# A change to a kernel

A Trainium2 kernel in raw Bass. Each change is traced through the code before it is run; then its result is given, and at the end why.

## The inputs

From the reference program:

~~~python
kernel_name = 'mk_conv_preact_d4_conv_nchw32_r4_824ed0'
~~~

The reference program's inputs, by name, type and shape:

~~~text
x: float32 [16, 32, 64, 64]
L0_conv_weights_r: float32 [4, 32, 32, 8, 16]
L0_conv_weights_i: float32 [4, 32, 32, 8, 16]
L1_conv_gain: float32 [1, 6]
L2_conv_weight: float32 [32, 32, 5, 5]
L3_conv_weights: float32 [32, 32, 64, 64]
~~~

## The kernel

This version passes the check below. Parts that the changes do not touch are left out, as marked.

~~~python
from contextlib import ExitStack
import numpy as np
import concourse.bass as bass
from concourse import mybir
F32 = mybir.dt.float32
F16 = mybir.dt.float16
I32 = mybir.dt.int32
ALU = mybir.AluOpType
ACT = mybir.ActivationFunctionType
AX = mybir.AxisListType
B, C, N = 16, 32, 64
P = 128
Q = B * C // P
IB = P // C
PIX = N * N
CH = 512
NCH = PIX // CH
ROWS = CH // N
SLOT = N // 2
# ... lines 20 to 27 left out
PS = 8
NB = 6
KS = 5
HN = N // 2
# ... lines 32 to 34 left out
START = 32
# ... lines 36 to 42 left out
    def two(m, k=2):
# ... lines 44 to 66 left out
    for half in range(2):
# ... lines 68 to 122 left out
class Program:
    def __init__(self, nc, ctx, ins, out):
        self.nc, self.ins, self.out, self.names = nc, ins, out, set()
        self.ctx = ctx
        self.X = self.sb(ctx, "X", [P, Q, PIX])
        self.ident = self.sb(ctx, "ident", [P, P])
# ... lines 129 to 131 left out
        self.st = self.sb(ctx, "st", [P, Q, 2])
# ... lines 133 to 135 left out
        self.rstd = self.sb(ctx, "rstd", [P, Q])
        self.shift = self.sb(ctx, "shift", [P, Q])
        self.eps = self.sb(ctx, "eps", [P, 2])
        self.banks = ctx.enter_context(nc.psum_tensor("bank", [P, 8, CH], F32))
# ... lines 140 to 145 left out
    def sb(self, ctx, name, shape, dt=F32):
        return ctx.enter_context(self.nc.sbuf_tensor(name, shape, dt))
    def sem(self, name):
        assert name not in self.names
        self.names.add(name)
        return self.ctx.enter_context(self.nc.semaphore(name))
# ... lines 152 to 154 left out
    def chunk_stats(self, dve, q, c, step):
        dve.sem_inc(self.pace, 1)
        dve.bn_stats(self.bn[:, c, :], self.X[:, q, c * CH:(c + 1) * CH]).then_inc(step, 1)
    def group_stats(self, dve, q, step):
        at = (NCH + 2) * q
        dve.wait_ge(step, at + NCH)
        dve.sem_inc(self.pace, 1)
        dve.bn_aggr(self.mv[:], self.bn[:].rearrange("p a b -> p (a b)")).then_inc(step, 1)
        dve.wait_ge(step, at + NCH + 1)
        dve.tensor_copy(self.st[:, q, 0:1], self.mv[:, 0:1])
        dve.scalar_tensor_tensor(self.st[:, q, 1:2], self.mv[:, 0:1], self.mv[:, 0:1], self.mv[:, 1:2],
                                 ALU.mult, ALU.add).then_inc(step, 1)
        dve.wait_ge(step, at + NCH + 2)
    def stats_stage(self, name, loads=(), copies=()):
        summed, read, deviation, done = (self.sem(f"{name}_{x}") for x in ("sum", "var", "dev", "norm"))
# ... lines 170 to 202 left out
    def normalise(self, act, dst, q, c, ready, patches=False):
        to, of = dst[:, c * CH:(c + 1) * CH], self.X[:, q, c * CH:(c + 1) * CH]
        if patches:
            to = to.rearrange("p (a y x) -> p a y x", a=PS, x=PS)
            of = of.rearrange("p (y a x) -> p a y x", y=PS, x=PS)
        act.activation(to, of, ACT.Identity,
                       scale=self.rstd[:, bass.ds(q, 1)], bias=self.shift[:, bass.ds(q, 1)]).then_inc(ready, 1)
def kernel_spectra_stage(pr, loads, filt):
    nc, ps = pr.nc, pr.psum
# ... lines 212 to 215 left out
    turned, rows_read = pr.sem("ks_turned"), pr.sem("ks_rows_read")
    made, made_read = pr.sem("ks_made"), pr.sem("ks_made_read")
    stored, step, eps = pr.kf_stored, pr.sem("ks_step"), pr.sem("ks_eps")
    x_groups = pr.ins["x"].rearrange("(q b) c h w -> q (b c) (h w)", b=IB)
    with ExitStack() as ctx:
        spec = [pr.sb(ctx, f"ks_spec{p}", [P, QUADS, 2, IB, N]) for p in range(2)]
        src = [pr.sb(ctx, f"ks_src{p}", [P, C // 2, 2, P]) for p in range(2)]
        rows = [pr.sb(ctx, f"ks_rows{p}", [P, 2, 2 * SLOT, C]) for p in range(2)]
        fw = pr.sb(ctx, "ks_fw", [P, N])
        fh, fh0 = (pr.sb(ctx, f"ks_{n}", [P, 2, P]) for n in ("fh", "fh0"))
        with nc.Block() as block:
# ... lines 227 to 249 left out
            def _(pe):
# ... lines 251 to 261 left out
                def transform_columns(n, p, u):
# ... lines 263 to 266 left out
                    def product(f, m, j, part, slots, mats):
                        half, at = slice(j * N, (j + 1) * N), SLOT * part + 4 * f
                        to = (f % 2 * 2 + m) * P
# ... lines 270 to 272 left out
                    for f in (2 * u, 2 * u + 1):
                        for m, part, j in np.ndindex(2, 2, 2):
                            last = product(f, m, j, part, 4, fh)
                    if u == 0:
                        for m, part, j in np.ndindex(2, 2, 2):
                            last = product(0, m, j, part, 1, fh0)
# ... lines 279 to 342 left out
class Forward:
    AHEAD = 3
    RING = 4
    def __init__(self, pr, ctx, name, mats, slot_at, rows_by_act, normal_by):
        self.pr, self.slot_at = pr, slot_at
        self.S = len(slot_at)
# ... lines 349 to 354 left out
        self.at = {u: n for n, u in enumerate(self.units)}
        self.rows_by = ["act" if j in rows_by_act else "dve" for j in range(NCH)]
        self.normal_by = normal_by
        self.turned, self.turned_read, self.high, self.made, self.kept = (
            pr.sem(f"{name}_{n}") for n in ("turned", "turned_read", "high", "made", "kept"))
        self.ready = {e: pr.sem(f"{name}_ready_{e}") for e in ("act", "dve", "pool")}
        self.rows_read = {e: pr.sem(f"{name}_rows_read_{e}") for e in ("act", "dve")}
        self.src = pr.sb(ctx, f"{name}_src", [P, self.RING, CH])
        self.th, self.tl = (pr.sb(ctx, f"{name}_{n}", [P, self.RING, CH], F16) for n in ("th", "tl"))
        self.rows = [pr.sb(ctx, f"{name}_rows{p}", [P, N, 2, 4 * self.S]) for p in range(2)]
# ... lines 365 to 382 left out
    def products(self, pe):
        ps, width = self.pr.psum, self.fh.shape[-1]
# ... lines 385 to 388 left out
        def turn(n):
            kind, q, i = self.units[n]
            if n >= self.RING:
                pe.wait_ge(self.turned_read, n - self.RING + 1)
            if kind == 0:
                e = self.normal_by(q, i)
                pe.wait_ge(self.ready[e], self.normal_count(e, q, i))
                for k in range(4):
                    m = pe.transpose(ps[n % 4][:, k * P:(k + 1) * P],
                                     self.src[:, (NCH * q + i) % self.RING, k * P:(k + 1) * P], self.pr.ident[:])
            else:
                if i == 0:
                    for e in ("act", "dve"):
                        if e in self.rows_by:
                            pe.wait_ge(self.rows_read[e], self.rows_count(e, q, NCH - 1))
                for k in range(4):
                    m = pe.transpose(ps[n % 4][:, k * P:(k + 1) * P],
                                     self.rows[q % 2][:, :, :, self.slot_at[i][k]].rearrange("p h r -> p (h r)"),
                                     self.pr.ident[:])
            m.then_inc(self.turned, 1)
# ... lines 409 to 424 left out
        turned = 0
# ... lines 426 to 439 left out
    def normalise(self, eng, e, q, j):
        pr = self.pr
        if q >= Q or self.normal_by(q, j) != e:
            return
        self.wait_source_free(eng, q, j)
        to, of = self.src[:, (NCH * q + j) % self.RING], pr.X[:, q, j * CH:(j + 1) * CH]
        scale, shift = pr.rstd[:, q:q + 1], pr.shift[:, q:q + 1]
        if e == "act":
            m = eng.activation(to, of, ACT.Identity, scale=scale, bias=shift)
        else:
            m = eng.tensor_scalar(to, of, scale, shift, ALU.mult, ALU.add)
        m.then_inc(self.ready[e], 1)
    def high_parts(self, act, keep):
        ps, units = self.pr.psum, self.units
# ... lines 454 to 479 left out
        ps, units = self.pr.psum, self.units
# ... lines 481 to 500 left out
def l0_forward_stage(pr, filt, mats, xb, wb, w_loaded, xb_loaded, y):
    nc, ps = pr.nc, pr.psum
    negated, moved = pr.sem("f0_negated"), [pr.sem(f"f0_moved{g}") for g in range(2)]
    S = KT // 4
    with ExitStack() as ctx:
        def normal_by(q, j):
            return "dve" if j in ((0, 1) if q == 0 else (2,)) else "act" if j in ((2,) if q == 0 else (6,)) else "pool"
# ... lines 508 to 511 left out
        with nc.Block() as block:
            @block.sync
            def _(sp):
                for p in range(2):
                    sp.wait_ge(pr.kf_stored[p], START + 16 * (C // IB))
                for w in range(4):
                    for part, n in enumerate(("L0_conv_weights_r", "L0_conv_weights_i")):
                        to = (w % 2 * 2 + part) * C
                        sp.dma_start(wb[to:to + C, w // 2].rearrange("p o x y -> p (o x y)"),
                                     pr.ins[n][w].rearrange("i o x y -> i (o x y)")).then_inc(w_loaded, 16)
                for q in range(Q - 1):
# ... lines 523 to 529 left out
                    for w in range(4):
                        for part in range(2):
                            to = (w % 2 * 2 + part) * C
# ... lines 533 to 540 left out
            def last_group(eng, copy, blocks):
                eng.wait_ge(negated, S * Q)
                for w in blocks:
                    n = len(L0_BLOCKS[w])
                    for part in range(2):
                        to = (w % 2 * 2 + part) * C
# ... lines 547 to 581 left out
def l0_mix_stage(pr, filt, xb, wb, w_loaded, xb_loaded, y):
    nc, ps = pr.nc, pr.psum
# ... lines 584 to 587 left out
    with ExitStack() as ctx:
        scaled = pr.sb(ctx, "c2_scaled", [P, C, KS * KS])
        parts = [pr.sb(ctx, f"c2_part{i}", [P, C, KS * KS], F16) for i in range(2)]
        with nc.Block() as block:
            @block.tensor
            def _(pe):
                pe.wait_ge(w_loaded, 16 * 8)
                pe.wait_ge(xb_loaded, 16 * 8 * (Q - 1))
                for t in range(KT // 4):
                    for n in range(PAIR):
                        for w in range(4):
# ... lines 599 to 603 left out
                            last = pe.matmul(ps[m // 16][w * C:(w + 1) * C, m % 16 * 2 * B:(m % 16 + 1) * 2 * B],
# ... lines 605 to 634 left out
def inverse_stage(pr, name, y, slots, modes, mats, rows4, loads, copies):
    nc, ps = pr.nc, pr.psum
    K = P // 2 if 2 * modes <= P // 2 else P
    SG = slots // 4
    HG = N // rows4 // 4
    AHEAD = 3
    per = CH // (rows4 * N)
    staged, turned, turned_read = (pr.sem(f"{name}_{n}") for n in ("staged", "turned", "turned_read"))
    made, made_read, turned2, turned2_read = (pr.sem(f"{name}_{n}") for n in
                                              ("made", "made_read", "turned2", "turned2_read"))
    pixels, added, step, next_const = (pr.sem(f"{name}_{n}") for n in ("pixels", "added", "step", "next_const"))
    padded = pr.sem(f"{name}_padded")
    with ExitStack() as ctx:
        yq = pr.sb(ctx, f"{name}_yq", [P, SG, modes, 2, IB])
        cols = pr.sb(ctx, f"{name}_cols", [P, slots, IB, C])
        rows = pr.sb(ctx, f"{name}_rows", [P, N, slots, 2])
        tt = [pr.sb(ctx, f"{name}_tt{p}", [P, CH]) for p in range(4)]
        mh, mh0, mw = mats
        with nc.Block() as block:
# ... lines 654 to 675 left out
            def _(pe):
                pe.sem_inc(turned, START)
                with pe.Fori(0, Q) as q:
                    def turn(s):
                        pe.wait_ge(staged, SG * q + s + 1)
                        if s >= 4:
                            pe.wait_ge(turned_read, SG * q + s - 3)
                        pe.sem_inc(pr.pace, 1)
                        for b in range(IB):
                            m = pe.transpose(ps[s % 4][0:K, b * P:(b + 1) * P],
                                             yq[:, s].rearrange("p k r b -> p (k r) b")[:, :, b], pr.ident[:])
                        m.then_inc(turned, 1)
# ... lines 688 to 729 left out
            def _(dve):
# ... lines 731 to 733 left out
                with dve.Fori(0, Q) as q:
# ... lines 735 to 741 left out
                    dve.wait_ge(added, START + NCH * q + NCH)
# ... lines 743 to 745 left out
            def _(act):
                with act.Fori(0, Q) as q:
                    def copy_columns(s):
                        act.wait_ge(turned, START + SG * q + s + 1)
                        act.copy(cols[0:K, 4 * s:4 * s + 4].rearrange("p s b o -> p b s o"),
                                 ps[s % 4][0:K, :].rearrange("p (b s o) -> p b s o", b=IB, s=4)
                                 ).then_inc(turned_read, 1)
# ... lines 753 to 760 left out
                    for g in range(HG):
# ... lines 762 to 764 left out
                        act.copy(tt[g % 4][:], ps[g % 4][:]).then_inc(turned2_read, 1)
def l3_inverse_stage(pr, xm, mats):
    nc, ps = pr.nc, pr.psum
    SG = SLOT // 4
    turned, first, first_read, made, pixels, added, stored = (pr.sem(f"i3_{n}") for n in (
        "turned", "first", "first_read", "made", "pixels", "added", "stored"))
    turned_read, made_read = ([pr.sem(f"i3_{n}{e}") for e in range(2)] for n in ("turned_read", "made_read"))
# ... lines 772 to 775 left out
    with ExitStack() as ctx:
        cols = pr.sb(ctx, "i3_cols", [P, IB, C, Q, SLOT])
        t = xm[:].rearrange("p s k r b -> p (s k r b)").rearrange("p (r h m) -> p r h m", r=2, h=N)
        def wait_read(eng, sems, by, n):
            for e in range(2):
                if e in by[:n]:
                    eng.wait_ge(sems[e], by[:n].count(e))
        with nc.Block() as block:
            @block.sync
            def _(sp):
                for c in range(NCH):
                    for q in range(Q):
                        sp.wait_ge(added, Q * c + q + 1)
                        at = slice(c * CH, (c + 1) * CH)
                        sp.dma_start(out_groups[q][:, at], pr.X[:, q, at]).then_inc(stored, 16)
                sp.wait_ge(stored, 16 * NCH * Q)
            @block.tensor
            def _(pe):
                def turn(b):
                    for a in range(SG * b, SG * b + SG):
                        q, half = a % SG // 2, a % 2
                        if a >= 4:
                            wait_read(pe, turned_read, turned_by, a - 3)
                        for s in range(4):
                            m = pe.transpose(ps[a % 4][:, s * P:(s + 1) * P],
                                             xm[:, 4 * half + s, :, :, IB * q + b].rearrange("p k r -> p (k r)"),
                                             pr.ident[:])
                        m.then_inc(turned, 1)
                def first_slot(b):
                    wait_read(pe, turned_read, turned_by, SG * b + SG)
                    pe.matmul(ps[4 + b][:, 0:P], m0[:], cols[:, b, :, :, 0].rearrange("p o q -> p (o q)"),
                              start=True, stop=True).then_inc(first, 1)
                def columns(b):
                    pe.wait_ge(first_read, b + 1)
                    for k in range(SG * b, SG * b + SG):
                        if k < 4:
                            wait_read(pe, turned_read, turned_by, SLOT - 3 + k)
# ... lines 813 to 828 left out
                for c in range(NCH):
                    if c >= 2:
                        pe.wait_ge(added, Q * (c - 1))
# ... lines 832 to 838 left out
            def copy_turned(eng, copy, e, a):
                if turned_by[a] == e:
                    b, q, half = a // SG, a % SG // 2, a % 2
                    eng.wait_ge(turned, a + 1)
                    copy(cols[:, b, :, q, 16 * half:16 * half + 16].rearrange("p o (s k) -> p o s k", s=4),
                         ps[a % 4][:].rearrange("p (s k o) -> p o s k", s=4, k=4)).then_inc(turned_read[e], 1)
            def copy_made(eng, copy, e, k):
                if made_by[k] == e:
                    eng.wait_ge(made, k + 1)
# ... lines 848 to 850 left out
            def _(dve):
# ... lines 852 to 864 left out
                for c in range(NCH):
                    dve.wait_ge(pixels, c + 1)
                    for q in range(Q):
                        x = pr.X[:, q, c * CH:(c + 1) * CH]
                        dve.tensor_tensor(x, x, ps[4 * (c % 2) + q][:], ALU.add).then_inc(added, 1)
            @block.scalar
            def _(act):
                for a in range(SLOT):
                    copy_turned(act, act.copy, 1, a)
                for k in range(SLOT):
                    copy_made(act, act.copy, 1, k)
def l1_edge_stage(pr, means, tables, edge, mm):
    nc, ps = pr.nc, pr.psum
    window, meant = (pr.sem(f"e1_{n}") for n in ("window", "meant"))
    seq, root, picked, spread = (pr.sem(f"e1_{n}") for n in ("seq", "root", "picked", "spread"))
    zeroed = pr.sem("e1_zeroed")
    gained, mask, mats = (pr.sem(f"e1_{n}") for n in ("gained", "mask", "mats"))
    HALO = ROWS + 2
    with ExitStack() as ctx:
        wide, pick, spread_m, shift_m, shift_rows = means
        dft, same, band, high_mask = tables
        gain, mk, md = pr.sb(ctx, "e1_gain", [NB, 1]), pr.sb(ctx, "e1_mk", [P, 2]), pr.sb(ctx, "e1_md", [P, 2, P])
        wq = pr.sb(ctx, "e1_wq", [P, Q, 252])
        sh = pr.sb(ctx, "e1_sh", [P, 3])
        m = pr.sb(ctx, "e1_m", [P, HALO, N + 2])
        d = pr.sb(ctx, "e1_d", [P, HALO, N])
        v = pr.sb(ctx, "e1_v", [P, HALO, N])
        g1, g2 = pr.sb(ctx, "e1_g1", [P, ROWS, N]), pr.sb(ctx, "e1_g2", [P, ROWS, N])
        es = pr.sb(ctx, "e1_es", [P, PS])
# ... lines 894 to 899 stand in the diff
                sp.dma_start(gain[:], pr.ins["L1_conv_gain"].rearrange("a n -> n a")).then_inc(gained, 16)
            @block.scalar
# ... lines 902 to 907 stand in the diff
                order = [2 * g + k for k in range(2) for g in range(PS // 2)]
                def mean(q, s, to, of):
                    at = slice(s // 2 * 2 * B, (s // 2 + 1) * 2 * B)
                    first = 124 - s % 2 * B
                    return pe.matmul(to[at, :], wq[:, q, first:first + 2 * B], of, start=q == 0 and s in started,
                                     stop=False, skip_group_check=True)
                for q in range(Q):
                    pe.wait_ge(window, q + 1)
                    rows = pr.X[:, q, :].rearrange("p (h w) -> p h w", w=N)
                    started = (0, 2, 4, 6)
                    for s in order:
                        mean(q, s, ps[0], pr.X[:, q, s * CH:(s + 1) * CH])
                    started = (1, 2, 4, 6)
                    for s in order:
                        if s > 0:
                            mean(q, s, ps[1][:, 0:N], rows[:, ROWS * s - 1, :])
                    started = (0, 2, 4, 6)
                    for s in order:
                        if s < PS - 1:
                            last = mean(q, s, ps[6][:, 0:N], rows[:, ROWS * s + ROWS, :])
                for q in range(Q):
                    last = pe.matmul(ps[3][:, 0:1], shift_m[:, q * P:(q + 1) * P], pr.shift[:, q:q + 1],
                                     start=q == 0, stop=q == Q - 1)
                last.then_inc(meant, 1)
                pe.wait_ge(gained, 16)
                pe.matmul(ps[4][:, 0:1], band[:], gain[:], start=True, stop=True).then_inc(mask, 1)
                pe.wait_ge(mats, 4)
                pe.matmul(ps[5][:, 0:2 * P], dft[:], md[:].rearrange("p t n -> p (t n)"), start=True,
                          stop=True).then_inc(mask, 1)
                pe.wait_ge(seq, 11)
                for s in range(PS):
                    last = pe.matmul(ps[2][0:B, s * PS:(s + 1) * PS], pick[:, B * s:B * s + B], es[:],
                                     start=True, stop=True)
# ... lines 941 to 947 stand in the diff
            def _(dve):
                count = [0]
                def then(ins):
                    count[0] += 1
                    ins.then_inc(seq, 1)
                    dve.wait_ge(seq, count[0])
                for q in range(Q):
                    dve.tensor_scalar(wq[:, q], wide[:, 12 - IB * q:12 - IB * q + 252], pr.rstd[:, q:q + 1], None,
                                      ALU.mult).then_inc(window, 1)
# ... lines 957 to 959 left out
                dve.tensor_scalar(sh[:], shift_rows[:], ps[3][:, 0:1], None, ALU.mult).then_inc(zeroed, 1)
                dve.wait_ge(zeroed, 3)
                dve.tensor_scalar(m[:, 1:1 + ROWS, 1:1 + N], ps[0][:].rearrange("p (h w) -> p h w", w=N),
                                  sh[:, 0:1], None, ALU.add)
                dve.tensor_scalar(m[:, 0, 1:1 + N], ps[1][:, 0:N], sh[:, 1:2], None, ALU.add)
                then(dve.tensor_scalar(m[:, HALO - 1, 1:1 + N], ps[6][:, 0:N], sh[:, 2:3], None, ALU.add))
                dve.scalar_tensor_tensor(v[:], m[:, :, 1:1 + N], 2.0, m[:, :, 0:N], ALU.mult, ALU.add)
# ... lines 967 to 969 left out
                then(dve.tensor_tensor(v[:], v[:], m[:, :, 2:2 + N], ALU.add))
                dve.wait_ge(mats, 1)
                dve.tensor_tensor(mk[:, 1:2], mk[:, 0:1], high_mask[:], ALU.mult).then_inc(mats, 1)
                then(dve.scalar_tensor_tensor(g1[:], d[:, 1:1 + ROWS], 2.0, d[:, 0:ROWS], ALU.mult, ALU.add))
                then(dve.tensor_tensor(g1[:], g1[:], d[:, 2:2 + ROWS], ALU.add))
                dve.wait_ge(mats, 2)
                for t in range(2):
                    dve.tensor_scalar(md[:, t, :], dft[:], mk[:, t:t + 1], None, ALU.mult).then_inc(mats, 1)
                then(dve.tensor_tensor(g2[:], v[:, 2:2 + ROWS], v[:, 0:ROWS], ALU.subtract))
                then(dve.tensor_tensor(g2[:], g2[:], g2[:], ALU.mult))
                then(dve.tensor_tensor(g1[:], g1[:], g1[:], ALU.mult))
                then(dve.tensor_tensor(g2[:], g2[:], g1[:], ALU.add))
                then(dve.memset(lo[:], 0.0))
                dve.wait_ge(mask, 2)
                for t in range(2):
                    dve.tensor_tensor(mm[:, t, :], ps[5][:, t * P:(t + 1) * P], same[:], ALU.mult)
                dve.wait_ge(root, 1)
                then(dve.tensor_reduce(es[:], g1[:].rearrange("p y (c x) -> p c y x", x=PS), AX.XY, ALU.add))
                dve.wait_ge(picked, 1)
                then(dve.tensor_scalar(eb[:], ps[2][0:B, 0:N], 1.0 / (PS * PS), None, ALU.mult))
                then(dve.tensor_reduce(lo[:, 0:1], eb[:], AX.X, ALU.min))
                then(dve.tensor_scalar(eb[:], eb[:], lo[:, 0:1], None, ALU.subtract))
                then(dve.tensor_reduce(lo[:, 1:2], eb[:], AX.X, ALU.max))
                then(dve.tensor_scalar(lo[:, 2:3], lo[:, 1:2], 1e-6, None, ALU.add))
# ... lines 994 to 1082 stand in the diff
        self.raw = pr.sb(ctx, "c2_raw", [P, C, KS * KS])
        self.high, self.low = (pr.sb(ctx, f"c2_{n}", [P, 3, 3, 4, C], F16) for n in ("w_high", "w_low"))
        self.largest = pr.sb(ctx, "c2_largest", [P, 1])
        self.high_odd, self.low_odd = (pr.sb(ctx, f"c2_{n}", [P, 3, 3, 4, C], F16) for n in ("w_high_odd", "w_low_odd"))
        self.top = pr.sb(ctx, "c2_top", [1, 1])
        self.ones = pr.sb(ctx, "c2_ones", [1, P])
        self.power = pr.sb(ctx, "c2_power", [P, 4])
        self.loaded, self.found, self.spread = (pr.sem(f"c2_{n}") for n in (
# ... lines 1091 to 1099 left out
    def find_largest(self, dve):
        dve.wait_ge(self.loaded, 64)
        dve.tensor_reduce(self.largest[:], self.raw[:].rearrange("p o y -> p (o y)"), AX.X, ALU.max,
                          apply_absolute_value=True)
    def odd_copies(self):
        return [(to[a:a + 2 * C], of[2 * C - a:4 * C - a]) for a in (0, 2 * C)
                for to, of in ((self.high_odd, self.high), (self.low_odd, self.low))]
    def spread_largest(self, pe):
        bank = self.pr.psum[7]
        pe.transpose(bank[0:1, 0:P], self.largest[:], self.pr.ident[:]).then_inc(self.spread, 1)
        pe.wait_ge(self.found, 1)
        pe.matmul(bank[:, P:P + 1], self.ones[:], self.top[:], start=True, stop=True).then_inc(self.spread, 1)
        pe.wait_ge(self.found, 2)
    def find_power(self, dve):
        bank, power = self.pr.psum[7], self.power
        dve.wait_ge(self.spread, 1)
        dve.tensor_reduce(self.top[:], bank[0:1, 0:P], AX.X, ALU.max).then_inc(self.found, 1)
        dve.wait_ge(self.spread, 2)
# ... lines 1118 to 1125 left out
    def lay_out(self, dve, scaled, parts, seq):
        flat = "p o y -> p (o y)"
        dve.tensor_scalar(scaled[:].rearrange(flat), self.raw[:].rearrange(flat), self.power[:, 3:4], W_UP,
                          ALU.mult, ALU.mult).then_inc(seq, 1)
        dve.wait_ge(seq, 1)
        dve.tensor_copy(parts[0][:].rearrange(flat), scaled[:].rearrange(flat)).then_inc(seq, 1)
# ... lines 1132 to 1138 left out
        for to, of in zip((self.high, self.low), parts):
# ... lines 1140 to 1144 left out
def l2_stage(pr, filt):
    nc, ps = pr.nc, pr.psum
    ready, padded, high, low = ([pr.sem(f"c2_{n}{b}") for b in range(IB)] for n in ("ready", "padded", "high", "low"))
    conv, added, step, scales = (pr.sem(f"c2_{n}") for n in ("conv", "added", "step", "scales"))
# ... lines 1149 to 1151 left out
    with ExitStack() as ctx:
# ... lines 1153 to 1155 left out
        with nc.Block() as block:
# ... lines 1157 to 1163 left out
            def pad(eng, copy, q, b):
                eng.wait_ge(ready[b], 4 * q + 4)
                for p in range(4):
                    at, ry = slice(p * C, (p + 1) * C), row_parity(b, p)
                    I = R[at, b, 1 - ry:1 - ry + HN]
                    for to, of in ((slice(0, HP, HP - 1), slice(1, HP - 2, HP - 4)),) if p % 2 == 0 else (
                            (slice(HP - 2, HP - 1), slice(HP - 3, HP - 2)), (slice(HP - 1, HP), slice(1, 2))):
                        copy(I[:, :, to], I[:, :, of]).then_inc(padded[b], 1)
                eng.wait_ge(padded[b], PADS * q + 6)
                first, second = R[0:2 * C, b], R[2 * C:P, b]
                even, odd = (first, second) if b % 2 == 0 else (second, first)
                copy(even[:, 0:HP:HP - 1, :], even[:, 1:HP - 2:HP - 4, :]).then_inc(padded[b], 1)
                copy(odd[:, HP - 2, :], odd[:, HP - 3, :]).then_inc(padded[b], 1)
                copy(odd[:, HP - 1, :], odd[:, 1, :]).then_inc(padded[b], 1)
            def low_part(eng, q, b):
                eng.wait_ge(high[b], q + 1)
# ... lines 1180 to 1182 left out
            def _(act):
                act.wait_ge(scales, 1)
                def group(q, pads):
                    def normalise(b):
                        at = slice(b * C, (b + 1) * C)
                        act.wait_ge(low[b], START + q)
                        for p in range(4 if pads else 2):
                            to, of = parity(q, b, p)
                            act.activation(to, of, ACT.Identity, scale=nrm[at, 0, bass.ds(q, 1)],
                                           bias=nrm[at, 1, bass.ds(q, 1)]).then_inc(ready[b], 1)
# ... lines 1193 to 1209 left out
            def _(pool):
                for b in range(IB):
                    pool.sem_inc(low[b], START)
# ... lines 1213 to 1216 left out
            def _(pe):
                pr.keep_warm(pe, 26)
                for q in range(Q):
                    for n in range(TILES // 2):
                        pair, half = n % 2, n // 2
                        pe.wait_ge(added, START + 32 * q + 8 * n - 24)
# ... lines 1223 to 1246 left out
            def _(dve):
# ... lines 1248 to 1251 left out
                for b in range(IB):
                    at = slice(b * C, (b + 1) * C)
                    for p in range(2, 4):
                        to, of = parity(0, b, p)
# ... lines 1256 to 1259 left out
                with dve.Fori(0, Q) as q:
                    for n in range(TILES // 2):
                        half = n // 2
# ... lines 1263 to 1268 left out
                        for odd, oy, ox in np.ndindex(2, 2, 2):
# ... lines 1270 to 1274 left out
                            of = ps[2 * n + (oy + odd) % 2][o * C:(o + 1) * C, :]
# ... lines 1276 to 1281 left out
def l3_forward_stage(pr, mats, xm, kf0, loaded0):
    with ExitStack() as ctx:
        def normal_by(q, j):
            return "dve" if q == 0 and j < 2 else "act" if q == 0 and j == 2 else "pool"
# ... lines 1286 to 1311 left out
def l3_mix_stage(pr, xm, kf0, loaded):
    nc, ps = pr.nc, pr.psum
    PAIRS = SLOT // 8
    UNITS = 4
    H = N // 2
    staged, copied, mixed, mixed_read, fix, zeroed = (pr.sem(f"m3_{n}") for n in (
        "staged", "copied", "mixed", "mixed_read", "fix", "zeroed"))
    with ExitStack() as ctx:
# ... lines 1320 to 1331 left out
        with nc.Block() as block:
            @block.sync
            def _(sp):
                load_kernel_spectra(sp, pr, kf[1], 0, 1, loaded[1])
                with sp.Fori(1, PAIRS) as i:
                    for p in range(2):
                        sp.wait_ge(mixed, START + UNITS * i + 2 * p - 2)
# ... lines 1339 to 1343 left out
            def _(dve):
                def stage(i, l):
                    for j in range(2):
                        dve.tensor_copy(real(l, j, 0), spectrum(i, l, j, 0).rearrange("p k r b -> p k (r b)"))
                        for s2 in range(2):
                            of, to = spectrum(i, l, j, s2), imaginary(l, j, s2)
                            dve.tensor_copy(to[:, :, B:2 * B], of[:, :, 0, :])
                            last = dve.tensor_scalar(to[:, :, 0:B], of[:, :, 1, :], -1.0, None, ALU.mult)
                    return last
                for l in range(UNITS):
# ... lines 1354 to 1357 left out
                    last = stage(0, l)
                    if l < 2:
                        last.then_inc(fix, 1)
# ... lines 1361 to 1363 left out
                        last = dve.tensor_copy(imaginary(l, 0, 0)[:, 0, B:2 * B], xm[0:C, 0, H * l, 1, :])
                    last.then_inc(staged, 1)
                with dve.Fori(1, PAIRS) as i:
                    for l in range(UNITS):
                        dve.wait_ge(mixed, START + UNITS * i + l - 1)
                        stage(i, l).then_inc(staged, 1)
            @block.tensor
            def _(pe):
                pe.sem_inc(mixed, START)
                pr.keep_warm(pe, 16)
                pe.wait_ge(zeroed, 2)
                with pe.Fori(0, PAIRS) as i:
                    for l in range(UNITS):
                        p, half = l // 2, l % 2
                        if half == 0:
                            pe.wait_ge(loaded[p], 64 * i + 64)
                        pe.wait_ge(staged, UNITS * i + l + 1)
                        pe.wait_ge(copied, UNITS * i + l + 1)
                        pe.wait_ge(mixed_read, START + UNITS * i + l - 1)
                        pe.sem_inc(pr.pace, 1)
                        for m in range(H):
                            for j in range(2):
                                at = (2 * p + j) * C
                                last = pe.matmul(ps[4 * half + m // 8][at:at + C, m % 8 * N:(m % 8 + 1) * N],
# ... lines 1388 to 1390 left out
                        last.then_inc(mixed, 1)
            @block.scalar
            def _(act):
                act.sem_inc(mixed_read, START)
# ... lines 1395 to 1398 left out
                def read(i, l):
                    act.wait_ge(mixed, START + UNITS * i + l + 1)
                    p, half = l // 2, l % 2
# ... lines 1402 to 1413 left out
                with act.Fori(1, PAIRS) as i:
                    for l in range(UNITS):
                        act.wait_ge(mixed, START + UNITS * i + l - 1)
# ... lines 1417 to 1422 left out
def matrices(pr, ctx, shapes, dt=F32):
    tiles = [pr.sb(ctx, f"c_{n}", shape, dt) for n, shape in shapes]
    return tiles, [(t, n) for t, (n, _) in zip(tiles, shapes)]
def four_layers(nc, ins, out, stop=None):
    with ExitStack() as ctx:
        pr = Program(nc, ctx, ins, out)
# ... lines 1429 to 1431 left out
        with ExitStack() as first:
            filt = Filter5(pr, first)
            with ExitStack() as layer:
                fwd, fwd_loads = matrices(pr, layer, [("l0_fw", [P, 2, 4 * KT]), ("l0_fh", [P, 2, 2 * KX])], F16)
                inv, inv_loads = matrices(pr, layer, [("l0_ih", [P, P]), ("l0_iw", [P, 4 * N])])
                kernel_spectra_stage(pr, fwd_loads + inv_loads + last_loads, filt)
                pr.stats_stage("n0")
                y = pr.sb(layer, "l0_y", [P, KT // 4, P // 4, 2, B])
                with ExitStack() as inner:
                    w_loaded, xb_loaded = pr.sem("l0_weights"), pr.sem("l0_xb_loaded")
                    xb = pr.sb(inner, "l0_xb", [P, 2, Q, KT, K2, 2, IB])
                    wb = pr.sb(inner, "l0_wb", [P, 2, C, K2, KT])
                    l0_forward_stage(pr, filt, (*fwd, None), xb, wb, w_loaded, xb_loaded, y)
                    l0_mix_stage(pr, filt, xb, wb, w_loaded, xb_loaded, y)
                tables, table_loads = matrices(pr, layer, [("l1_dft", [P, P]), ("l1_same", [P, P]),
                                                           ("l1_band", [NB, P]), ("l1_high", [P, 1])])
                means, mean_loads = matrices(pr, layer, [("l1_mean", [P, 264]), ("l1_pick", [P, P]),
                                                         ("l1_spread", [B, Q * P]), ("l1_shift", [P, Q * P]),
                                                         ("l1_rows", [P, 3])])
# ... lines 1451 to 1457 stand in the diff
                l1_filter_stage(pr, mm, edge)
            if stop == 1: return dump(pr)
            pr.stats_stage("n2")
            l2_stage(pr, filt)
        if stop == 2: return dump(pr)
        with ExitStack() as layer:
            xm = pr.sb(layer, "xm", [P, SLOT // 4, N, 2, B])
            with ExitStack() as inner:
                kf0 = pr.sb(inner, "m3_kf0", [P, 2, C, N])
                loaded = [pr.sem(f"m3_load{p}") for p in range(2)]
# ... lines 1468 to 1471 left out
def dump(pr):
    s = pr.sem("dump")
    with pr.nc.Block() as block:
        @block.sync
        def _(sp):
            og = pr.out.rearrange("(q b) c h w -> q (b c) (h w)", b=IB)
            for q in range(Q):
                sp.dma_start(og[q], pr.X[:, q, :]).then_inc(s, 16)
# ... lines 1480 to 1493 left out
~~~

## The check

Each version is built for the chip and then run in the instruction-level simulator with its race detector on. The run must end, and the outputs must be finite and agree with the reference within bounds. A version can fail by a data race, a semaphore race, a deadlock, NaN or inf, wrong values, a read of memory that it has not written, or a refusal by the build. The simulator fills memory that was never written with NaN and refuses most reads of bytes that still belong to an earlier tile.

## Change 1, to the kernel above

~~~diff
--- before.py
+++ after.py
@@ -894,6 +894,10 @@
         eb = pr.sb(ctx, "e1_eb", [B, N])
         lo = pr.sb(ctx, "e1_lo", [B, 4])
         sq_eps = pr.sb(ctx, "e1_eps", [P, 1])
+        def widen(copy, q):
+            of = ps[3 + 4 * (q // 2)][:, q * N:(q + 1) * N].rearrange("p (s c) -> p s c", c=PS)
+            return copy(edge[:, q].rearrange("p s (c x) -> p s c x", x=PS),
+                        of.unsqueeze(3).broadcast_to([P, PS, PS, PS]))
         with nc.Block() as block:
             @block.sync
             def _(sp):
@@ -902,6 +906,9 @@
             def _(act):
                 act.wait_ge(seq, 10)
                 act.activation(g1[:], g2[:], ACT.Sqrt, bias=sq_eps[:, 0:1]).then_inc(root, 1)
+                act.wait_ge(spread, 1)
+                for q in range(Q // 2):
+                    widen(act.copy, q)
             @block.tensor
             def _(pe):
                 pr.keep_warm(pe, 16)
@@ -941,7 +948,7 @@
                 last.then_inc(picked, 1)
                 pe.wait_ge(seq, 18)
                 for q in range(Q):
-                    last = pe.matmul(ps[3][:, q * N:(q + 1) * N], spread_m[:, q * P:(q + 1) * P], eb[:],
+                    last = pe.matmul(ps[3 + 4 * (q // 2)][:, q * N:(q + 1) * N], spread_m[:, q * P:(q + 1) * P], eb[:],
                                      start=True, stop=True)
                 last.then_inc(spread, 1)
             @block.vector
@@ -994,89 +1001,150 @@
                 then(dve.reciprocal(lo[:, 3:4], lo[:, 2:3]))
                 then(dve.tensor_scalar(eb[:], eb[:], lo[:, 3:4], 0.5, ALU.mult, ALU.mult))
                 dve.wait_ge(spread, 1)
-                dve.tensor_copy(edge[:].rearrange("p q n -> p (q n)"), ps[3][:, 0:Q * N])
+                for q in range(Q // 2, Q):
+                    widen(dve.tensor_copy, q)
 def l1_filter_stage(pr, mm, edge):
     nc, ps = pr.nc, pr.psum
-    ready, turned = pr.sem("p1_ready"), pr.sem("p1_turned")
-    turned_read, filtered, added, scaled = (pr.sem(f"p1_{n}") for n in ("turned_read", "filtered", "added", "scaled"))
-    finished, step = pr.sem("p1_finished"), pr.sem("p1_step")
+    UNITS, AHEAD, RING = NCH * Q, 3, 3
+    ready = {e: pr.sem(f"p1_ready_{e}") for e in ("act", "dve", "pool")}
+    squared = {e: pr.sem(f"p1_squared_{e}") for e in ("act", "dve")}
+    turned, turned_read, filtered = (pr.sem(f"p1_{n}") for n in ("turned", "turned_read", "filtered"))
+    scaled, finished, added, summed = (pr.sem(f"p1_{n}") for n in ("scaled", "finished", "added", "summed"))
+    def normal_by(n):
+        return {1: "dve", 2: "pool"}.get(n, "act") if n < AHEAD else "pool" if n % NCH in (2, 6) else "act"
+    def square_by(n):
+        return "dve" if n % NCH in (1, 3, 5) else "act"
+    def count(by, e, n):
+        return sum(by(m) == e for m in range(n))
     with ExitStack() as ctx:
-        src = pr.sb(ctx, "p1_src", [P, PIX])
+        src = pr.sb(ctx, "p1_src", [P, NCH, CH])
         tt = [pr.sb(ctx, f"p1_tt{p}", [P, CH]) for p in range(2)]
-        tmp = [pr.sb(ctx, f"p1_tmp{p}", [P, PS, PS * PS]) for p in range(2)]
+        tmp = [pr.sb(ctx, f"p1_tmp{p}", [P, 2 * PS, HN]) for p in range(RING)]
+        waste = {e: pr.sb(ctx, f"p1_waste_{e}", [P, 2 * PS, HN]) for e in squared}
+        sums = pr.sb(ctx, "p1_sums", [P, Q, 2, NCH])
+        def block_of(n):
+            q, j = divmod(n, NCH)
+            rows, half = divmod(j, 2)
+            return pr.X[:, q, :].rearrange("p (s y x) -> p s y x", s=4, x=N)[:, rows, :, HN * half:HN * half + HN]
+        def result(n, t):
+            two = pr.banks[:, 2 + 2 * (n % RING):4 + 2 * (n % RING)]
+            return two.rearrange("p h (y t x) -> p t (h y) x", t=2, x=HN)[:, t]
+        def normalise(eng, e, n):
+            if n >= UNITS or normal_by(n) != e:
+                return
+            q, j = divmod(n, NCH)
+            if q:
+                eng.wait_ge(turned, n - NCH + 1)
+            to = src[:, j].rearrange("p (k y x) -> p k y x", k=4, x=PS)
+            of = block_of(n).rearrange("p y (k x) -> p k y x", x=PS)
+            scale, shift = pr.rstd[:, q:q + 1], pr.shift[:, q:q + 1]
+            if e == "act":
+                m = eng.activation(to, of, ACT.Identity, scale=scale, bias=shift)
+            else:
+                m = eng.tensor_scalar(to, of, scale, shift, ALU.mult, ALU.add)
+            m.then_inc(ready[e], 1)
         with nc.Block() as block:
             @block.tensor
             def _(pe):
-                pe.sem_inc(turned, START)
+                def turn(n):
+                    e = normal_by(n)
+                    pe.wait_ge(ready[e], count(normal_by, e, n + 1))
+                    if n >= 2:
+                        pe.wait_ge(turned_read, n - 1)
+                    for k in range(4):
+                        m = pe.transpose(ps[n % 2][:, k * P:(k + 1) * P], src[:, n % NCH, k * P:(k + 1) * P],
+                                         pr.ident[:])
+                    m.then_inc(turned, 1)
                 pr.keep_warm(pe, 6)
-                with pe.Fori(0, Q) as q:
-                    def turn(j):
-                        pe.wait_ge(ready, NCH * q + j + 1)
-                        if j >= 2:
-                            pe.wait_ge(turned_read, NCH * q + j - 1)
-                        for k in range(4):
-                            m = pe.transpose(ps[j % 2][:, k * P:(k + 1) * P],
-                                             src[:, (4 * j + k) * P:(4 * j + k + 1) * P], pr.ident[:])
-                        m.then_inc(turned, 1)
-                    turn(0)
-                    for j in range(NCH):
-                        if j + 1 < NCH:
-                            turn(j + 1)
-                        pe.wait_ge(turned_read, NCH * q + j + 1)
-                        if j == 0:
-                            pe.wait_ge(added, START + NCH * q)
-                        if j >= 2:
-                            pe.wait_ge(added, START + NCH * q + j - 1)
-                        for k in range(4):
-                            for h in range(2):
-                                at = slice(h * PS * PS, (h + 1) * PS * PS)
-                                m = pe.matmul(ps[2 + 2 * (j % 2) + h][:, k * P:(k + 1) * P],
-                                              tt[j % 2][at, k * P:(k + 1) * P], mm[at, :, at], start=True, stop=True)
-                        m.then_inc(filtered, 1)
+                turn(0)
+                for n in range(UNITS):
+                    if n + 1 < UNITS:
+                        turn(n + 1)
+                    pe.wait_ge(turned_read, n + 1)
+                    if n >= RING:
+                        pe.wait_ge(added, n - RING + 1)
+                    for k in range(4):
+                        for h in range(2):
+                            at = slice(h * PS * PS, (h + 1) * PS * PS)
+                            to = ps[2 + 2 * (n % RING) + h][:].rearrange("p (y t k x) -> p k t y x", t=2, k=4, x=PS)
+                            m = pe.matmul(to[:, k], tt[n % 2][at, k * P:(k + 1) * P], mm[at, :, at],
+                                          start=True, stop=True)
+                    m.then_inc(filtered, 1)
             @block.scalar
             def _(act):
-                with act.Fori(0, Q) as q:
-                    act.wait_ge(turned, START + NCH * q)
-                    for j in range(3):
-                        pr.normalise(act, src, q, j, ready, True)
-                    for j in range(NCH):
-                        act.wait_ge(turned, START + NCH * q + j + 1)
-                        if j >= 2:
-                            act.wait_ge(filtered, NCH * q + j - 1)
-                        act.copy(tt[j % 2][:], ps[j % 2][:]).then_inc(turned_read, 1)
-                        if j + 3 < NCH:
-                            pr.normalise(act, src, q, j + 3, ready, True)
+                def square(n):
+                    if square_by(n) == "act":
+                        q, j = divmod(n, NCH)
+                        act.wait_ge(added, n + 1)
+                        if count(square_by, "act", n):
+                            act.wait_ge(squared["act"], count(square_by, "act", n))
+                        act.activation(waste["act"][:], block_of(n), ACT.Square, scale=1.0 / N,
+                                       accum_out=sums[:, q, 1, j:j + 1]).then_inc(squared["act"], 1)
+                for n in range(AHEAD):
+                    normalise(act, "act", n)
+                for n in range(UNITS):
+                    act.wait_ge(turned, n + 1)
+                    if n >= 2:
+                        act.wait_ge(filtered, n - 1)
+                    act.copy(tt[n % 2][:], ps[n % 2][:]).then_inc(turned_read, 1)
+                    normalise(act, "act", n + AHEAD)
+                    if n >= AHEAD:
+                        square(n - AHEAD)
+                for n in range(UNITS - AHEAD, UNITS):
+                    square(n)
             @block.vector
             def _(dve):
-                dve.sem_inc(added, START)
-                with dve.Fori(0, Q) as q:
-                    for j in range(NCH):
-                        dve.wait_ge(filtered, NCH * q + j + 1)
-                        if j >= 2:
-                            dve.wait_ge(finished, NCH * q + j - 1)
-                        two = pr.banks[:, 2 + 2 * (j % 2):4 + 2 * (j % 2)].rearrange("p h (k t n) -> p t k h n", k=4, t=2)
-                        at = edge[:, q, PS * j:PS * j + PS].rearrange("p (k h) -> p k h", h=2)
-                        dve.tensor_tensor(tmp[j % 2][:].rearrange("p (k h) n -> p k h n", h=2), two[:, 1],
-                                          at.unsqueeze(3).broadcast_to([P, 4, 2, PS * PS]),
-                                          ALU.mult).then_inc(scaled, 1)
-                        x = pr.X[:, q, j * CH:(j + 1) * CH].rearrange("p (y k h x) -> p k h y x", y=PS, h=2, x=PS)
-                        dve.tensor_tensor(x, x, two[:, 0].rearrange("p k h (y x) -> p k h y x", x=PS),
-                                          ALU.add).then_inc(added, 1)
-                        if j >= 2:
-                            pr.chunk_stats(dve, q, j - 2, step)
-                    for j in (NCH - 2, NCH - 1):
-                        dve.wait_ge(finished, NCH * q + j + 1)
-                        pr.chunk_stats(dve, q, j, step)
-                    pr.group_stats(dve, q, step)
+                def scale(n):
+                    q, j = divmod(n, NCH)
+                    dve.wait_ge(filtered, n + 1)
+                    if n >= RING:
+                        dve.wait_ge(finished, n - RING + 1)
+                    at = edge[:, q, :].rearrange("p (s h) x -> p s h x", h=2)[:, j // 2, :, HN * (j % 2):HN * (j % 2) + HN]
+                    dve.tensor_tensor(tmp[n % RING][:].rearrange("p (h y) x -> p h y x", h=2),
+                                      result(n, 1).rearrange("p (h y) x -> p h y x", h=2),
+                                      at.unsqueeze(2).broadcast_to([P, 2, PS, HN]), ALU.mult).then_inc(scaled, 1)
+                def add(n):
+                    q, j = divmod(n, NCH)
+                    dve.wait_ge(finished, n + 1)
+                    x = block_of(n)
+                    dve.scalar_tensor_tensor(x, result(n, 0), 1.0, x, ALU.mult, ALU.add,
+                                             accum_out=sums[:, q, 0, j:j + 1]).then_inc(added, 1)
+                def square(n):
+                    if square_by(n) == "dve":
+                        q, j = divmod(n, NCH)
+                        dve.wait_ge(added, n + 1)
+                        if count(square_by, "dve", n):
+                            dve.wait_ge(squared["dve"], count(square_by, "dve", n))
+                        dve.scalar_tensor_tensor(waste["dve"][:], block_of(n), 1.0 / PIX, block_of(n), ALU.mult, ALU.mult,
+                                                 accum_out=sums[:, q, 1, j:j + 1]).then_inc(squared["dve"], 1)
+                for n in range(AHEAD):
+                    normalise(dve, "dve", n)
+                for n in range(UNITS):
+                    scale(n)
+                    if n >= 2:
+                        square(n - 2)
+                    if n:
+                        add(n - 1)
+                add(UNITS - 1)
+                for n in (UNITS - 2, UNITS - 1):
+                    square(n)
+                dve.wait_ge(added, UNITS)
+                for e in squared:
+                    dve.wait_ge(squared[e], count(square_by, e, UNITS))
+                dve.tensor_reduce(pr.st[:].rearrange("p q t -> p (q t)"), sums[:].rearrange("p q t c -> p (q t) c"),
+                                  AX.X, ALU.add).then_inc(summed, 1)
+                dve.wait_ge(summed, 1)
+                dve.tensor_scalar(pr.st[:, :, 0], pr.st[:, :, 0], 1.0 / PIX, None, ALU.mult).then_inc(summed, 1)
+                dve.wait_ge(summed, 2)
             @block.gpsimd
             def _(pool):
-                with pool.Fori(0, Q) as q:
-                    for j in range(NCH):
-                        pool.wait_ge(scaled, NCH * q + j + 1)
-                        pool.wait_ge(added, START + NCH * q + j + 1)
-                        x = pr.X[:, q, j * CH:(j + 1) * CH].rearrange("p (y a x) -> p a y x", y=PS, x=PS)
-                        pool.tensor_tensor(x, x, tmp[j % 2][:].rearrange("p a (y x) -> p a y x", x=PS),
-                                           ALU.add).then_inc(finished, 1)
+                for n in range(AHEAD):
+                    normalise(pool, "pool", n)
+                for n in range(UNITS):
+                    pool.wait_ge(scaled, n + 1)
+                    x = block_of(n)
+                    pool.tensor_tensor(x, x, tmp[n % RING][:], ALU.add).then_inc(finished, 1)
+                    normalise(pool, "pool", n + AHEAD)
 class Filter5:
     def __init__(self, pr, ctx):
         self.pr = pr
@@ -1451,7 +1519,7 @@
                 inverse_stage(pr, "i0", y, KT, P // 4, (inv[0], inv[0], inv[1]), 4, mean_loads + table_loads,
                               filt.odd_copies())
                 if stop == 0: return dump(pr)
-                edge = pr.sb(layer, "edge", [P, Q, N])
+                edge = pr.sb(layer, "edge", [P, Q, PS, N])
                 mm = pr.sb(layer, "mm", [P, 2, P])
                 pr.stats_stage("n1")
                 l1_edge_stage(pr, means, tables, edge, mm)
~~~

### Trace

1. The hunks in order.
 - Edge stage: adds `widen`, which reads bank 3 or 7 and writes `edge[:, q]`.
 - Scalar queue: waits `spread`, then widens q 0 and 1.
 - Tensor queue: the spread products for q 2 and 3 move to bank 7.
 - Vector queue: widens q 2 and 3.
 - Filter stage: `Fori` loops are unrolled to 32 units. The semaphores become `ready` (three), `squared` (two), `turned`, `turned_read`, `filtered`, `scaled`, `finished`, `added` and `summed`. Buffers are `src`, `tt` (two), `tmp` (three), `waste` (two) and `sums`. PSUM uses banks 0-1 for turns and 2-7 for results. bn_stats gives way to accumulated sums written to `pr.st`.
 - `edge` grows to [P, Q, PS, N].

2. Edge values. For q=1, `of` is bank 3 columns 64:128 as [P,8,8], repeated over x. It lands in `edge[p,1,s,8c+x]`. For q=2 the bank is 3+4=7, columns 128:192, and the product writes the same place. Before, unit j read `edge[:, q, PS*j + c]`, so s is the patch row and c the patch column. All 8×64 elements of each q are written, and the four q are split 2/2 between the engines. The copies have three free dims from PSUM into SBUF, legal for ScalarE and VectorE.

3. Could ScalarE and VectorE collide in a bank here? They read 3 and 7, separate banks. TensorE's last write there carries `spread`; the Trainium skill's page on TensorE says matmuls complete in order, so the q=0..2 products have landed too. The earlier VectorE read of `ps[3][:, 0:1]` into `sh` comes before `seq` 18, which TensorE awaits. ScalarE increments `root` before its `spread` wait, so no cycle forms.

4. Space. `edge` is now 4·8·64·4 = 8 KiB, was 1 KiB. The filter stage holds 16+4+6+4 KiB and 256 B against 24 KiB. The `xb`/`wb` buffers of the layer's inner scope are already gone. Growth is small and the total has hidden terms, so no sum is formed. Semaphores rise by four; the printed names come below the 256 on the core, of which some are reserved.

5. Geometry of a unit. `block_of(n)` takes s=4, hence y=16, and gives [P,16,32]. Its source view is [P,4,16,8], matching `src[:, j]` as k=4, y=16, x=8. Each 128-column piece holds two stacked patches: h=0 on partitions 0-63 after the turn, h=1 on 64-127. The product uses `tt[at]` with `mm[at, :, at]`, as before.

6. Output pattern. `"p (y t k x) -> p k t y x"` with t=2,k=4,x=8 gives y=8. `to[:, k]` is [P,2,8,8], three free dims, 128 elements in order t,y,x, matching [64,2,64]. The prior version already gave a [P,128] output for the same moving shape, so a shape that differs but agrees in count is accepted. The columns are y·64+t·32+k·8+x. `result(n,t)` splits y,t,x=32, and (h y) merges since 8·64=512. It yields [P,16,32] in block order. Each product is a start/stop group on disjoint columns: clearing bits leaves the earlier data, and nothing accumulates. The two row tiles h go to two different banks.

7. Edge factor. For j=3: s index 1, h 0..1, columns 32:64, giving rows 2-3 of patches, the right half. `block_of` for j=3 has rows=1, half=1. They agree. Broadcast to [P,2,8,32] matches `tmp` and `result`.

8. Ready counts. `normal_by`: 0 act, 1 dve, 2 pool; then pool for 6,10,14,18,22,26,30, act otherwise. Turn(6) waits `ready["pool"]` ≥ 2: units 2 and 6. Pool issues unit 6 after finishing 3. Turn(6) precedes product 5; finishing 3 needs `scaled` 4, which needs product 3, already issued. No cycle. Unit 10 waits `turned` ≥ 3, which frees `src` slot 2.

9. Ring reuse. Product 3 writes banks 2,3 after `added` ≥ 1, that is add(0), issued in VectorE's trip 1 after scale(1). Scale(0) had completed, through `scaled`, pool and `finished`. Middle trip n=17: needs `added` 15, add(14), issued in VectorE trip 15 after scale(15), whose product precedes 17. Last n=31: `added` 29, add(28) in trip 29. `tmp[n % 3]` waits `finished` ≥ n-2, which is unit n-3. `tt[n % 2]` waits `filtered` ≥ n-1, unit n-2. Bank n%2 waits `turned_read` ≥ n-1, also unit n-2. All counts are exact.

10. ScalarE's order. Trip n copies, normalises n+3, then square(n-3) waits `added` ≥ n-2. That add is in VectorE trip n-2, requiring product n-2 and turn(n-1); unit n-1 was normalised by act in trip n-4 or by pool after finishing n-4. For n=7: added 5, add(4), product 5, turn(6), pool after finishing 3. All upstream of the wait. The tail squares 29-31 follow the last copy, and VectorE's final adds need no more of ScalarE. VectorE's square(n-2) waits `added` ≥ n-1, and add(n-2) was issued in trip n-1.

11. Races on X. Is pool's write of unit n ordered behind normalise(n)'s read? The chain ready → turned → turned_read → filtered → scaled covers it. Add waits `finished` ≥ n+1; both squares wait `added`. Units 2k and 2k+1 interleave in rows while two engines work on them, but bytes are disjoint. The last layer's `cols` writes by two engines interleave similarly in the passing code, so a byte-exact detector is indicated.

12. Same-engine hazards. Each `waste` reuse waits its own `squared` count. `sums` columns are distinct per unit. Before the reduction VectorE waits `added` 32 and both `squared` totals (20 act, 12 dve), then `summed` 1 before rescaling `pr.st`.

13. Statistics. Sum of x is divided by PIX. ScalarE's Square of x/64 is x²/4096; VectorE uses 1/PIX = 1/4096. So `st` holds mean and mean square, which is what `group_stats` formed as mean²+var. In add, in0 is PSUM and in1 SBUF: one PSUM tensor input only. Pool touches SBUF only. That `accum_out` overwrites rather than adds rests on the builder; the Trainium skill does not say it outright, and `sums` is not zeroed.

14. Each semaphore is incremented by one engine, so no wait can be met by mixed increments. `keep_warm` is left out; it runs on TensorE before turn(0).

15. Forecast: nothing printed fails. The riskiest access is product n rewriting banks 2+2(n%3) and the next; `pe.wait_ge(added, n - RING + 1)` closes it. Remaining doubt lies in the accumulator outputs and the four-dim matmul output.

Verdict before the run: it passes the check (chance of passing: 82 in 100).

### Result

The version passed the check. It also gave the right result on a Trainium2 chip.

## Why change 1 passed

A near version failed with a data race:

~~~text
PsumBankConflict: PSUM bank conflict (core 0): Activation READ(bank) and the earlier DVE READ(bank) both use PSUM bank 3, partitions 0-31, and nothing orders them: the earlier instruction is DVE instruction #407 and engine Activation is only synchronized with DVE instructions through #405.
Prior Instruction I-3895 : DVE TensorCopy out=[dt.float32@edge_set+1536:[[2048, 128], [1, 512]]] in=[dt.float32@bank_set+1728:[[4096, 128], [1, 64], [0, 8]]] 
Current Instruction I-3697 : ACT TensorCopy wait:S[e1_spread]>=1 out=[dt.float32@edge_set:[[2048, 128], [1, 512]]] in=[dt.float32@bank_set+1536:[[4096, 128], [1, 64], [0, 8]]] 
~~~

From that version to this one:

~~~diff
--- before.py
+++ after.py
@@ -896,5 +896,5 @@
         sq_eps = pr.sb(ctx, "e1_eps", [P, 1])
         def widen(copy, q):
-            of = ps[3][:, q * N:(q + 1) * N].rearrange("p (s c) -> p s c", c=PS)
+            of = ps[3 + 4 * (q // 2)][:, q * N:(q + 1) * N].rearrange("p (s c) -> p s c", c=PS)
             return copy(edge[:, q].rearrange("p s (c x) -> p s c x", x=PS),
                         of.unsqueeze(3).broadcast_to([P, PS, PS, PS]))
@@ -949,5 +949,5 @@
                 pe.wait_ge(seq, 18)
                 for q in range(Q):
-                    last = pe.matmul(ps[3][:, q * N:(q + 1) * N], spread_m[:, q * P:(q + 1) * P], eb[:],
+                    last = pe.matmul(ps[3 + 4 * (q // 2)][:, q * N:(q + 1) * N], spread_m[:, q * P:(q + 1) * P], eb[:],
                                      start=True, stop=True)
                 last.then_inc(spread, 1)
~~~

The easiest place to break was `widen`, run by two engines with only the `spread` wait in front of each. ScalarE handles q 0 and 1, VectorE handles q 2 and 3, and no wait stands between them. `ps[3 + 4 * (q // 2)]` in both `widen` and the spread product sends q 0, 1 to bank 3 and q 2, 3 to bank 7, so the two unordered readers never share a bank.

The near version kept `ps[3]` for every q. Its message names the pair. The DVE copy reads `bank_set+1728`, which is 1536 + 3·64, so q=3. The ACT copy reads `bank_set+1536`, so q=0. Both use bank 3, and the columns are disjoint. The rule comes from the message and the PSUM skill page alike: two engines on one bank and quadrant at once collide, reads against reads included.

The six result banks of the filter stage are the other risk. Product n rewrites a pair only after `pe.wait_ge(added, n - RING + 1)`, and `add` follows `finished`, hence the scale of the same unit. Both of VectorE's reads of that pair are therefore over. For n=31 the wait is 29, met by add(28).

The trace in hindsight. The forecast was right. Step 3 decided it: it asked whether ScalarE and VectorE meet in one bank and closed it with banks 3 and 7, exactly the lines the near version lacks. The recount gave `edge` 8 KiB, four more semaphores, product 31 waiting for 29, and 20 and 12 squares. The pass settles the doubts of steps 6 and 13: the multi-dim matmul output builds, and `accum_out` into the never-zeroed `sums` gives right statistics. Step 13 rested on the builder for that, step 4 formed no total, step 11 inferred a byte-exact detector, and step 14 left `keep_warm` unseen.

To carry over. When a PSUM read is split between ScalarE and VectorE behind one shared wait, check that the two halves lie in different banks (or quadrants), since disjoint columns and read-only access do not prevent a collision.
